# A change to a kernel

A Trainium2 kernel in Tile for eight cores. Each change is traced through the code before it is run; then its result is given, and at the end why.

## The inputs

From the reference program:

~~~python
kernel_name = 'mk_seq_postln_d1_jaxref_r4_feef26'
_drawn_inputs = setup_float32
def setup_float32(seed: int=0):
    np.random.seed(seed)
    _w = jnp.asarray
    def _L0_attn_setup():
        import jax, jax.numpy as jnp
        import numpy as np
        B, N, C = (8, 1024, 256)
        key = jax.random.key(0)
        k1, k2, k3 = jax.random.split(key, 3)
        x = jax.random.normal(k1, (B, N, C), dtype=jnp.float32)
        w_qkv = jax.random.normal(k2, (3 * C, C), dtype=jnp.float32) * C ** (-0.5)
        w_conv1 = jax.random.normal(k3, (C,), dtype=jnp.float32) * C ** (-0.5)
        return {'x': x, 'w_qkv': w_qkv, 'w_conv1': w_conv1}
    _L0_attn_in = _L0_attn_setup()
    def _L0_ffn_setup():
        import jax, jax.numpy as jnp
        import numpy as np
        D = 256
        H = 192
        E = 8
        K = 2
        NS = 2
        ROUTE_SCALE = 1.0
        def _gated_mlp(x, w1, w2):
            h = x @ w1.T
            y, g = jnp.split(h, 2, axis=-1)
            return y * jax.nn.silu(g) @ w2.T
        key = jax.random.key(0)
        ks = jax.random.split(key, 6)
        s = 0.02
        return {'x': jax.random.normal(ks[0], (2, 256, D), jnp.float32), 'gate_w': jax.random.normal(ks[1], (E, D), jnp.float32) * s, 'W1': jax.random.normal(ks[2], (E, 2 * H, D), jnp.float32) * s, 'W2': jax.random.normal(ks[3], (E, D, H), jnp.float32) * s, 'Ws1': jax.random.normal(ks[4], (2 * NS * H, D), jnp.float32) * s, 'Ws2': jax.random.normal(ks[5], (D, NS * H), jnp.float32) * s}
    _L0_ffn_in = _L0_ffn_setup()
    _d = {'L0_attn_x': _L0_attn_in['x'], 'L0_attn_w_qkv': _L0_attn_in['w_qkv'], 'L0_attn_w_conv1': _L0_attn_in['w_conv1'], 'L0_ffn_gate_w': _L0_ffn_in['gate_w'], 'L0_ffn_W1': _L0_ffn_in['W1'], 'L0_ffn_W2': _L0_ffn_in['W2'], 'L0_ffn_Ws1': _L0_ffn_in['Ws1'], 'L0_ffn_Ws2': _L0_ffn_in['Ws2']}
    _x0 = _d['L0_attn_x']
    _d['L0_attn_x'] = jax.random.normal(jax.random.fold_in(jax.random.key(0), 1), (2, 2048, 256), dtype=_x0.dtype)
    del _x0
    return _d
def setup_float32(seed=0):
    import zlib
    import numpy as np
    out = dict(_drawn_inputs(seed))
    spreads = {}
    factors = {'L0_ffn_gate_w': 8.0,
     'L0_ffn_W1': 8.0,
     'L0_ffn_W2': 8.0,
     'L0_ffn_Ws1': 2.875,
     'L0_ffn_Ws2': 2.794}
    for name, (base, spread) in spreads.items():
        noise = np.random.default_rng([zlib.crc32(name.encode()), seed]).standard_normal(out[name].shape)
        drawn = base * np.exp(spread * noise) if base else spread * noise
        out[name] = jnp.asarray(drawn.astype(out[name].dtype))
    for name, factor in factors.items():
        out[name] = (out[name] * factor).astype(out[name].dtype)
    return out
def setup_inputs():
    return {k: jnp.asarray(v).astype(jnp.bfloat16) for k, v in setup_float32(0).items()}
~~~

## The kernel

This version passes the check below.

~~~python
import ml_dtypes
import numpy as np
import concourse.tile as tile
from concourse import mybir
import concourse.bass as bass
import concourse.bass_isa as bass_isa
from concourse.replica_groups import get_cc_xor_peer_info
F32 = mybir.dt.float32
BF = mybir.dt.bfloat16
AF = mybir.ActivationFunctionType
ALU = mybir.AluOpType
AX = mybir.AxisListType
def input_shard_spec():
    return {
        "L0_attn_x": ("core_a", ("core_b", "hbm"), None),
        "L0_ffn_W1": (("core_a", "core_b"), None, "hbm"),
        "L0_ffn_W2": (("core_a", "core_b"), "hbm", None),
    }
def kernel(tc, ins, outs):
    nc = tc.nc
    x = ins["L0_attn_x"][:, :, :]
    wqkv = ins["L0_attn_w_qkv"][:, :]
    wc1 = ins["L0_attn_w_conv1"][:]
    gw = ins["L0_ffn_gate_w"]
    W1 = ins["L0_ffn_W1"]
    W2 = ins["L0_ffn_W2"]
    Ws1 = ins["L0_ffn_Ws1"][:, :]
    Ws2 = ins["L0_ffn_Ws2"][:, :]
    out = outs[0][:, :, :]
    NB = -1.0e30
    EPS = 1e-5
    tblnp = np.zeros((8, 128, 16), np.float32)
    for c in range(8):
        for q in range(8):
            own = (q // 4) == (c // 4)
            tblnp[c, :, q] = 0.0 if own else NB
            tblnp[c, :, 8 + q] = 1.0 if own else 0.0
    tbl_d = nc.inline_tensor(tblnp, name="own_sel_table")
    id_d = nc.inline_tensor(np.eye(128).astype(ml_dtypes.bfloat16), name="own_ident")
    from contextlib import ExitStack
    es = ExitStack()
    with es:
        cst = es.enter_context(tc.tile_pool(name="cst", bufs=1))
        wkl = es.enter_context(tc.tile_pool(name="wkl", bufs=12))
        dr = es.enter_context(tc.tile_pool(name="dr", bufs=1, space=bass.MemoryType.DRAM))
        wk = es.enter_context(tc.tile_pool(name="wk", bufs=10))
        pbig = es.enter_context(tc.tile_pool(name="pbig", bufs=4, space=bass.MemoryType.PSUM))
        pz = es.enter_context(tc.tile_pool(name="pz", bufs=1, space=bass.MemoryType.PSUM))
        psm = es.enter_context(tc.tile_pool(name="psm", bufs=2, space=bass.MemoryType.PSUM))
        ident = cst.tile([128, 128], BF, name="ident")
        cw = cst.tile([128, 2], BF, name="cw")
        x_sb = cst.tile([128, 4, 256], BF, name="x_sb")
        wq = cst.tile([128, 6, 256], BF, name="wq")
        wqv = wqkv.rearrange("(k p) d -> p k d", p=128)
        xv = x.flatten().rearrange("(p i d) -> p i d", p=128, i=4)
        nc.sync.dma_start(out=wq[:, 0:2, :], in_=wqkv[0:256, :].rearrange("(p k) d -> p k d", k=2))
        nc.scalar.dma_start(out=cw[:], in_=wc1.rearrange("(p k) -> p k", k=2))
        nc.sync.dma_start(out=x_sb[:, 0:2, :], in_=xv[:, 0:2, :])
        nc.sync.dma_start(out=x_sb[:, 2:4, :], in_=xv[:, 2:4, :])
        nc.sync.dma_start(out=ident[:], in_=id_d[:, :])
        nc.sync.dma_start(out=wq[:, 2:4, :], in_=wqv[:, 2:4, :])
        ws1n = cst.tile([128, 2, 768], BF, name="ws1n")
        w1n = cst.tile([128, 2, 384], BF, name="w1n")
        for e in range(2):
            nc.sync.dma_start(out=w1n[64 * e:64 * e + 64, :, :], in_=W1[e, :, :].rearrange("(s p j) d -> p s (j d)", s=2, p=64))
        nc.sync.dma_start(out=ws1n[:], in_=Ws1.rearrange("(s p j) d -> p s (j d)", s=2, p=128))
        nc.sync.dma_start(out=wq[:, 4:6, :], in_=wqv[:, 4:6, :])
        w2n = cst.tile([128, 2, 192], BF, name="w2n")
        ws2n = cst.tile([128, 2, 384], BF, name="ws2n")
        nc.sync.dma_start(out=ws2n[:], in_=Ws2.rearrange("(k p) h -> p k h", p=128))
        gpid = nc.gpsimd.partition_id()
        tbl = cst.tile([128, 16], F32, name="tbl")
        nc.gpsimd.dma_start(out=tbl[:], in_=tbl_d[:, :, :][bass.ds(gpid, 1), :, :].rearrange("o r f -> (o r) f"))
        gwn = cst.tile([128, 256], BF, name="gwn")
        nc.vector.memset(gwn[:], 0.0)
        nc.sync.dma_start(out=gwn[0:8, :], in_=gw[:, :])
        spid = nc.sync.partition_id()
        nc.scalar.preload_act_table_set("natural_log_exp_and_others")
        recv1 = cst.tile([128, 8, 2], F32, name="recv1")
        w1all = cst.tile([128, 8, 768], BF, name="w1all")
        w2all = cst.tile([128, 8, 384], BF, name="w2all")
        recvm = cst.tile([128, 8, 1], F32, name="recvm")
        recva = cst.tile([128, 8, 3], F32, name="recva")
        every = [cst.tile([128, 8, 256], BF, name="every%d" % i) for i in range(4)]
        cc = es.enter_context(tc.collective(
            replica_groups=[list(range(8))],
            shared_outs=[recv1[:], recvm[:], recva[:], w1all[:], w2all[:]] + [e[:] for e in every], sems=11))
        ET = mybir.EngineType
        es.enter_context(tc.manual_schedule(engines={ET.PE, ET.Activation, ET.DVE, ET.Pool}))
        ones = cst.tile([128, 512], BF, name="ones")
        nc.vector.memset(ones[:], 1.0)
        wd = cst.tile([128, 4, 128], BF, name="wd")
        nc.vector.memset(wd[:], 0.0)
        nhalf = cst.tile([128, 1], F32, name="nhalf")
        nc.vector.memset(nhalf[:], -0.5)
        om = cst.tile([128, 128], BF, name="om")
        nc.vector.memset(om[:], -1.0 / 256.0)
        dum = cst.tile([128, 1], F32, name="dum")
        nc.gpsimd.partition_all_reduce(dum[:], nhalf[:], 128, bass_isa.ReduceOp.max)
        warm = pz.tile([128, 512], F32, name="z1")
        for n in (512, 512, 512, 256):
            nc.tensor.matmul(warm[:, 0:n], lhsT=ones[:, 0:128], rhs=ones[:, 0:n], start=True, stop=True)
        def evac(dst, src, eng):
            if eng == "v":
                nc.vector.tensor_copy(dst, src)
            else:
                nc.scalar.copy(dst, src)
        def transposes(dst, blocks, eng):
            n = len(blocks)
            pt = pbig.tile([128, n, 128], BF, name="big")
            for i, b in enumerate(blocks):
                nc.tensor.transpose(pt[:, i, :b.shape[0]], b, ident[:b.shape[0], :b.shape[0]])
            evac(dst, pt[:], eng)
        xT = cst.tile([128, 2, 512], BF, name="xT")
        xcT = cst.tile([128, 2, 512], BF, name="xcT")
        wkT = cst.tile([128, 2, 2, 128], BF, name="wkT")
        wvT = cst.tile([128, 2, 2, 128], BF, name="wvT")
        gwT = cst.tile([128, 2, 8], BF, name="gwT")
        gwf = cst.tile([128, 2, 8], F32, name="gwf")
        gwc = cst.tile([128, 2, 2, 8], BF, name="gwc")
        ws1T = cst.tile([128, 2, 768], BF, name="ws1T")
        ws2T = cst.tile([128, 2, 384], BF, name="ws2T")
        w1m = cst.tile([128, 768], BF, name="w1m")
        w2m = cst.tile([128, 384], BF, name="w2m")
        def w1b(p, k, j, s):
            c = (3 * s + j) * 128
            return ws1T[:, k, c:c + 128] if p == 4 else w1all[:, 2 * p + k, c:c + 128]
        def w2b(p, j):
            c = 128 * j
            return ws2T[:, :, c:c + 128] if p == 4 else w2all[:, 2 * p:2 * p + 2, c:c + 128]
        yq = cst.tile([128, 15, 512], BF, name="yq")
        cy = cst.tile([128, 11], F32, name="cy")
        xs = cst.tile([128, 2, 512], BF, name="xs")
        order = [4, 0, 1, 2, 3]
        def u_wk(eng):
            transposes(wkT[:].rearrange("p a b c -> p (a b) c"),
                       [wq[:, 2 + kc, 128 * kd:128 * kd + 128] for kd in range(2) for kc in range(2)], eng)
        held = {}
        def u_ws1(s, eng):
            pt = pz.tile([128, 2, 384], BF, name="z0") if s else pbig.tile([128, 2, 384], BF, name="big")
            for kd in range(2):
                for j in range(3):
                    nc.tensor.transpose(pt[:, kd, 128 * j:128 * j + 128], ws1n[:, s, 256 * j + 128 * kd:256 * j + 128 * kd + 128], ident[:])
            held["ws1"] = pt
            if eng:
                evac(ws1T[:, :, 384 * s:384 * s + 384], pt[:], eng)
        def u_ws2():
            pt = pbig.tile([128, 2, 3, 128], BF, name="big")
            for kd in range(2):
                for j in range(3):
                    nc.tensor.transpose(pt[:, kd, j, :], ws2n[:, kd, :].rearrange("p (q j) -> p q j", j=3)[:, :, j], ident[:])
            held["ws2"] = pt
        def u_w1(s, eng):
            transposes(w1m[:, 384 * s:384 * s + 384].rearrange("p (b q) -> p b q", q=128),
                       [w1n[:, s, 128 * j:128 * j + 128] for j in range(3)], eng)
        def u_w2(eng):
            pt = pz.tile([128, 3, 128], BF, name="z1")
            for j in range(3):
                nc.tensor.transpose(pt[:, j, :], w2n[:].rearrange("p e (q j) -> p e q j", j=3)[:, :, :, j], ident[:])
            evac(w2m[:].rearrange("p (j d) -> p j d", j=3), pt[:], eng)
        LATE = {11, 12, 13, 14}
        BIAS = {10}
        ypt = {}
        def u_ym(n, ks=(0, 1)):
            p, j = order[n // 3], n % 3
            if 0 in ks:
                ypt[n] = pz.tile([128, 512], F32, name={11: "z1", 12: "z0"}[n]) if n in (11, 12) else pbig.tile([128, 512], F32, name="big")
            for k in ks:
                nc.tensor.matmul(ypt[n][:], lhsT=w1b(p, k, j, 0), rhs=(xs if n in LATE else xcT)[:, k, :], start=(k == 0), stop=(k == 1))
        def u_ye(n, eng):
            yp = ypt[n]
            if n in BIAS:
                nc.scalar.activation(yq[:, n, :], yp[:], AF.Identity, bias=cy[:, n:n + 1], scale=1.0)
            else:
                evac(yq[:, n, :], yp[:], eng)
        def u_y(n, eng):
            u_ym(n)
            u_ye(n, eng)
        st1 = cst.tile([128, 4, 6], F32, name="st1")
        mv1 = cst.tile([128, 4, 2], F32, name="mv1")
        vxe = cst.tile([128, 4], F32, name="vxe")
        def u_xst(i):
            nc.vector.bn_stats(st1[:, i, :], x_sb[:, i, :])
        def u_xagg():
            for i in range(4):
                nc.vector.bn_aggr(mv1[:, i, :], st1[:, i, :])
            nc.vector.tensor_scalar(vxe[:].unsqueeze(2), mv1[:, :, 1:2], EPS, None, op0=ALU.add)
        gps = []
        def u_gwt():
            gps.append(pbig.tile([128, 2, 128], BF, name="big"))
            for k in range(2):
                nc.tensor.transpose(gps[0][:, k, :], gwn[:, 128 * k:128 * k + 128], ident[:])
        def u_gw():
            nc.vector.tensor_copy(gwT[:], gps[0][:, :, 0:8])
        xgp = []
        def u_gwc1():
            gm_ps = psm.tile([128, 8], F32, name="sm")
            xgp.append(gm_ps)
            for k in range(2):
                nc.tensor.matmul(gm_ps[:], lhsT=om[:], rhs=gwT[:, k, :], start=(k == 0), stop=(k == 1))
        def u_gwc2():
            nc.vector.tensor_tensor(out=gwf[:], in0=gwT[:], in1=xgp[0][:].unsqueeze(1).to_broadcast([128, 2, 8]), op=ALU.add)
            nc.vector.tensor_copy(gwc[:, 0, :, :], gwf[:])
            nc.vector.tensor_tensor(out=gwc[:, 1, :, :], in0=gwf[:], in1=gwc[:, 0, :, :], op=ALU.subtract)
        def u_xg():
            xg_ps = pz.tile([128, 4, 2, 8], F32, name="z0")
            xgp.append(xg_ps)
            for i in range(4):
                for k in range(2):
                    nc.tensor.matmul(xg_ps[:, i, :, :], lhsT=xT[:, k, 128 * i:128 * i + 128], rhs=gwc[:, :, k, :],
                                     start=(i == 0 and k == 0), stop=False, skip_group_check=True)
        nwsb = cst.tile([128, 2], BF, name="nwsb")
        wvp = []
        def u_wv1():
            pt = pbig.tile([128, 2, 2, 128], BF, name="big")
            wvp.append(pt)
            for kd in range(2):
                for kc in range(2):
                    nc.tensor.transpose(pt[:, kd, kc, :], wq[:, 4 + kc, 128 * kd:128 * kd + 128], ident[:])
        def u_wv2():
            nc.scalar.copy(wvT[:], wvp[0][:])
        def u_wvm():
            nw_ps = psm.tile([128, 2], F32, name="sm")
            for kd in range(2):
                for kc in range(2):
                    nc.tensor.matmul(nw_ps[:, kd:kd + 1], lhsT=wq[:, 4 + kc, 128 * kd:128 * kd + 128], rhs=om[:, 0:1], start=(kc == 0), stop=(kc == 1))
            wvp.append(nw_ps)
        def u_wvm2():
            nc.vector.tensor_copy(nwsb[:], wvp[1][:])
        def u_xT(k, eng):
            transposes(xT[:, k, :].rearrange("p (b c) -> p b c", c=128), [x_sb[:, i, 128 * k:128 * k + 128] for i in range(4)], eng)
        kh = [(k, h) for k in range(2) for h in range(2)]
        def split(dst, src, scale=None):
            if scale is None:
                nc.vector.tensor_copy(dst[:, :, 0:1], src.unsqueeze(2))
                nc.vector.tensor_tensor(out=dst[:, :, 1:2], in0=src.unsqueeze(2), in1=dst[:, :, 0:1], op=ALU.subtract)
            else:
                nc.vector.tensor_scalar(dst[:, :, 0:1], src.unsqueeze(2), scale, None, op0=ALU.mult)
                nc.vector.scalar_tensor_tensor(out=dst[:, :, 1:2], in0=src.unsqueeze(2), scalar=scale, in1=dst[:, :, 0:1],
                                               op0=ALU.mult, op1=ALU.subtract)
        ub = psm.tile([128, 256], F32, name="sm")
        for k in range(2):
            nc.tensor.matmul(ub[:], lhsT=cw[:, k:k + 1].to_broadcast([128, 128]), rhs=wq[:, k, :], start=(k == 0), stop=(k == 1))
        agent = cst.tile([128, 4], F32, name="agent")
        scr = cst.tile([128, 4, 256], F32, name="scr")
        for i in range(4):
            nc.vector.tensor_tensor_reduce(out=scr[:, i, :], in0=x_sb[:, i, :], in1=ub[:], scale=1.0 / 16.0, scalar=0.0,
                                           op0=ALU.mult, op1=ALU.add, accum_out=agent[:, i:i + 1])
        u_xT(0, "a")
        u_xT(1, "a")
        u_wk("a")
        agb = cst.tile([128, 4, 2], BF, name="agb")
        split(agb, agent[:])
        scol_ps = psm.tile([128, 2], F32, name="sm")
        for k in range(2):
            for h in range(2):
                for i in range(4):
                    nc.tensor.matmul(scol_ps[:, k:k + 1], lhsT=x_sb[:, i, 128 * k:128 * k + 128], rhs=agb[:, i, h:h + 1],
                                     start=(i == 0 and h == 0), stop=(i == 3 and h == 1))
        u_xst(0)
        scol = cst.tile([128, 2, 2], BF, name="scol")
        split(scol, scol_ps[:])
        mn_ps = pz.tile([128, 512], F32, name="z1")
        for k in range(2):
            nc.tensor.matmul(mn_ps[:], lhsT=om[:], rhs=xT[:, k, :], start=(k == 0), stop=(k == 1))
        klp = psm.tile([128, 2], F32, name="sm")
        for c in range(2):
            for n, (k, h) in enumerate(kh):
                nc.tensor.matmul(klp[:, c:c + 1], lhsT=wkT[:, k, c, :], rhs=scol[:, k, h:h + 1], start=(n == 0), stop=(n == 3))
        kl_sb = cst.tile([128, 2], F32, name="kl_sb")
        nc.vector.tensor_copy(kl_sb[:], klp[:])
        inc1 = cc.remote_dma_broadcast_einops(recv1[:], kl_sb[:], remote_sem=cc.sems[0], repeat="R p f -> S p R f")
        cc.wait_inc(cc.sems[0], inc1, acquire=[recv1[:]])
        u_w1(0, "a")
        u_ws1(0, "a")
        u_wv1()
        u_wv2()
        u_w1(1, "a")
        def u_xc(k, lo=0, hi=512):
            nc.vector.tensor_tensor(out=xcT[:, k, lo:hi], in0=xT[:, k, lo:hi], in1=mn_ps[:, lo:hi], op=ALU.add)
        u_xc(0)
        u_xc(1, 0, 256)
        def send_w1(g):
            sl = slice(384 * g, 384 * g + 384)
            incw = cc.remote_dma_broadcast_einops(w1all[:, :, sl], w1m[:, sl], remote_sem=cc.sems[(7, 9)[g]], repeat="R p f -> S p R f")
            cc.wait_inc(cc.sems[(7, 9)[g]], incw, acquire=[w1all[:, :, sl]])
        def send_w2():
            incw2 = cc.remote_dma_broadcast_einops(w2all[:], w2m[:], remote_sem=cc.sems[8], repeat="R p f -> S p R f")
            cc.wait_inc(cc.sems[8], incw2, acquire=[w2all[:]])
        send_w1(0)
        klw = cst.tile([128, 2, 8], F32, name="klw")
        nc.vector.tensor_tensor(out=klw[:], in0=recv1[:].rearrange("p r c -> p c r"),
                                in1=tbl[:, 8:16].unsqueeze(1).to_broadcast([128, 2, 8]), op=ALU.mult)
        klc = cst.tile([128, 2], F32, name="klc")
        nc.vector.tensor_reduce(out=klc[:].unsqueeze(2), in_=klw[:], axis=AX.X, op=ALU.add)
        km1 = cst.tile([128, 1], F32, name="km1")
        nc.vector.tensor_reduce(out=km1[:], in_=klc[:], axis=AX.X, op=ALU.max)
        nc.vector.memset(w2n[:, 0, 0:1], 0.0)
        nc.sync.dma_start(out=w2n[:], in_=W2[:, :, :].rearrange("e p h -> p e h"))
        u_xc(1, 256, 512)
        kmx = cst.tile([128, 1], F32, name="kmx")
        nc.gpsimd.partition_all_reduce(kmx[:], km1[:], 128, bass_isa.ReduceOp.max)
        kld = cst.tile([128, 2], F32, name="kld")
        nc.vector.tensor_scalar(kld[:], klc[:], kmx[:], None, op0=ALU.subtract)
        u_ws1(1, None)
        u_ws2()
        u_ym(0, (0,))
        u_ym(1, (0,))
        u_ym(0, (1,))
        ecol = cst.tile([128, 2], F32, name="ecol")
        nc.scalar.activation(ecol[:], kld[:], AF.Exp)
        ecb = cst.tile([128, 2, 2], BF, name="ecb")
        split(ecb, ecol[:])
        u_xst(1)
        u_gwt()
        u_ye(0, "a")
        u_gw()
        b_ps = psm.tile([128, 3], F32, name="sm")
        for kd in range(2):
            for n, (k, h) in enumerate(kh):
                nc.tensor.matmul(b_ps[:, kd:kd + 1], lhsT=wq[:, 4 + k, 128 * kd:128 * kd + 128], rhs=ecb[:, k, h:h + 1], start=(n == 0), stop=(n == 3))
        for n, (k, h) in enumerate(kh):
            nc.tensor.matmul(b_ps[:, 2:3], lhsT=ones[:, 0:128], rhs=ecb[:, k, h:h + 1], start=(n == 0), stop=(n == 3))
        bb = cst.tile([128, 2, 2], BF, name="bb")
        split(bb, b_ps[:, 0:2])
        rin = cst.tile([128, 1], F32, name="rin")
        nc.vector.reciprocal(rin[:], b_ps[:, 2:3])
        u_ym(1, (1,))
        nc.vector.tensor_copy(ws2T[:], held["ws2"][:].rearrange("p k j d -> p k (j d)"))
        u_ye(1, "a")
        u_ym(2)
        l_ps = psm.tile([128, 4, 2], F32, name="sm")
        for i in range(4):
            for k in range(2):
                nc.tensor.matmul(l_ps[:, i, :], lhsT=xT[:, k, 128 * i:128 * i + 128], rhs=bb[:, k, :], start=(k == 0), stop=(k == 1))
        nc.scalar.copy(ws1T[:, :, 384:768], held["ws1"][:])
        lsum = cst.tile([128, 4], F32, name="lsum")
        nc.vector.tensor_reduce(out=lsum[:].unsqueeze(2), in_=l_ps[:], axis=AX.X, op=ALU.add)
        lm = cst.tile([128, 1], F32, name="lm")
        nc.vector.tensor_reduce(out=lm[:], in_=lsum[:], axis=AX.X, op=ALU.max)
        u_xst(2)
        gm = cst.tile([128, 1], F32, name="gm")
        nc.gpsimd.partition_all_reduce(gm[:], lm[:], 128, bass_isa.ReduceOp.max)
        nlm = cst.tile([128, 1], F32, name="nlm")
        nc.vector.tensor_scalar(nlm[:], gm[:], rin[:], -1.0, op0=ALU.mult, op1=ALU.mult)
        u_gwc1()
        u_gwc2()
        u_ym(3)
        u_ym(4)
        u_ye(2, "a")
        pf = cst.tile([128, 4], F32, name="pf")
        nc.scalar.activation(pf[:], lsum[:], AF.Exp, bias=nlm[:], scale=rin[:])
        u_w2("a")
        u_ym(5)
        pc = cst.tile([128, 4, 2], BF, name="pc")
        split(pc, pf[:])
        u_xst(3)
        incm = cc.remote_dma_broadcast_einops(recvm[:], nlm[:], remote_sem=cc.sems[1], repeat="R p f -> S p R f")
        cc.wait_inc(cc.sems[1], incm, acquire=[recvm[:]])
        u_ye(3, "a")
        u_ye(4, "a")
        yps = psm.tile([128, 3, 2], F32, name="sm")
        for k in range(2):
            for i in range(4):
                nc.tensor.matmul(yps[:, k, :], lhsT=x_sb[:, i, 128 * k:128 * k + 128], rhs=pc[:, i, :], start=(i == 0), stop=(i == 3))
        for i in range(4):
            nc.tensor.matmul(yps[:, 2, :], lhsT=ones[:, 0:128], rhs=pc[:, i, :], start=(i == 0), stop=(i == 3))
        avs = cst.tile([128, 3], F32, name="avs")
        nc.vector.tensor_reduce(out=avs[:].unsqueeze(2), in_=yps[:], axis=AX.X, op=ALU.add)
        inca = cc.remote_dma_broadcast_einops(recva[:], avs[:], remote_sem=cc.sems[2], repeat="R p f -> S p R f")
        cc.wait_inc(cc.sems[2], inca, acquire=[recva[:]])
        send_w1(1)
        send_w2()
        u_ye(5, "a")
        mm = cst.tile([128, 8], F32, name="mm")
        nc.vector.scalar_tensor_tensor(out=mm[:], in0=recvm[:].rearrange("p r o -> p (r o)"), scalar=-1.0, in1=tbl[:, 0:8], op0=ALU.mult, op1=ALU.add)
        nM = cst.tile([128, 1], F32, name="nM")
        nc.vector.tensor_reduce(out=nM[:], in_=mm[:], axis=AX.X, op=ALU.max, negate=True)
        wall = cst.tile([128, 8], F32, name="wall")
        nc.scalar.activation(wall[:], mm[:], AF.Exp, bias=nM[:], scale=1.0)
        u_wvm()
        u_xagg()
        u_y(6, "a")
        u_xg()
        u_y(7, "a")
        u_ym(8)
        u_ym(9, (0,))
        ycw = cst.tile([128, 3, 8], F32, name="ycw")
        nc.vector.tensor_tensor(out=ycw[:], in0=recva[:].rearrange("p r c -> p c r"),
                                in1=wall[:].unsqueeze(1).to_broadcast([128, 3, 8]), op=ALU.mult)
        yc = cst.tile([128, 3], F32, name="yc")
        nc.vector.tensor_reduce(out=yc[:].unsqueeze(2), in_=ycw[:], axis=AX.X, op=ALU.add)
        u_wvm2()
        yb = cst.tile([128, 2, 2], BF, name="yb")
        split(yb, yc[:, 0:2])
        ac_ps = psm.tile([128, 2], F32, name="sm")
        for c in range(2):
            for n, (k, h) in enumerate(kh):
                nc.tensor.matmul(ac_ps[:, c:c + 1], lhsT=wvT[:, k, c, :], rhs=yb[:, k, h:h + 1], start=(n == 0), stop=False)
            for k in range(2):
                nc.tensor.matmul(ac_ps[:, c:c + 1], lhsT=nwsb[:, k:k + 1].to_broadcast([128, 128]), rhs=yb[:, k, 0:1], start=False, stop=(k == 1))
        avcb = cst.tile([128, 2, 2], BF, name="avcb")
        rtot = cst.tile([128, 1], F32, name="rtot")
        nc.vector.reciprocal(rtot[:], yc[:, 2:3])
        split(avcb, ac_ps[:], rtot[:])
        avcol = cst.tile([128, 2], F32, name="avcol")
        nc.vector.tensor_scalar(avcol[:], ac_ps[:], rtot[:], None, op0=ALU.mult)
        def f_xs(k):
            nc.vector.tensor_scalar(xs[:, k, :], xcT[:, k, :], avcol[:, k:k + 1], None, op0=ALU.add)
        f_xs(0)
        u_ye(8, "a")
        u_ym(9, (1,))
        u_ym(10, (0,))
        q_ps = psm.tile([128, 20], F32, name="sm")
        for i in range(4):
            for k in range(2):
                nc.tensor.matmul(q_ps[:, i:i + 1], lhsT=xT[:, k, 128 * i:128 * i + 128], rhs=avcb[:, k, 0:1], start=(k == 0), stop=(k == 1))
        for k in range(2):
            nc.tensor.matmul(q_ps[:, 4:5], lhsT=avcb[:, k, 0:1].to_broadcast([128, 128]), rhs=avcb[:, k, 0:1], start=(k == 0), stop=(k == 1))
        var = cst.tile([128, 4], F32, name="var")
        nc.vector.scalar_tensor_tensor(out=var[:], in0=q_ps[:, 0:4], scalar=2.0 / 256.0, in1=vxe[:], op0=ALU.mult, op1=ALU.add)
        mva = cst.tile([128, 1], F32, name="mva")
        nc.vector.tensor_scalar(mva[:], q_ps[:, 4:5], 1.0 / 256.0, None, op0=ALU.mult)
        ev = cst.tile([128, 4], F32, name="ev")
        xgs = xgp[1]
        for k in range(2):
            nc.tensor.matmul(xgs[:], lhsT=avcb[:, k, 0:1].to_broadcast([128, 128]),
                             rhs=gwc[:, :, k, :].unsqueeze(1).to_broadcast([128, 4, 2, 8]), start=False, stop=False, skip_group_check=True)
            nc.tensor.matmul(xgs[:, :, 0, :], lhsT=avcb[:, k, 1:2].to_broadcast([128, 128]),
                             rhs=gwc[:, 0, k, :].unsqueeze(1).to_broadcast([128, 4, 8]), start=False, stop=(k == 1), skip_group_check=True)
        xga = cst.tile([128, 4, 8], F32, name="xga")
        nc.vector.tensor_reduce(out=xga[:], in_=xgs[:].rearrange("p i h g -> p i g h"), axis=AX.X, op=ALU.add)
        f_xs(1)
        lnv = cst.tile([128, 4], F32, name="lnv")
        nc.scalar.activation(lnv[:], var[:], AF.Ln, bias=mva[:], scale=1.0)
        R = cst.tile([128, 4], F32, name="R")
        nc.scalar.activation(R[:], lnv[:], AF.Exp, scale=-0.5)
        m8 = cst.tile([128, 4, 8], F32, name="m8")
        df = cst.tile([128, 4, 8], F32, name="df")
        dfr = cst.tile([128, 4, 8], F32, name="dfr")
        msk = cst.tile([128, 4, 8], F32, name="msk")
        for i in range(4):
            nc.vector.max(out=m8[:, i, :], in_=xga[:, i, :])
        dg = cst.tile([128, 4, 128], BF, name="dg")
        nc.vector.tensor_scalar(dg[:, 0, :], ident[:], R[:, 0:1], None, op0=ALU.mult)
        nc.vector.tensor_tensor(out=df[:], in0=xga[:], in1=m8[:, :, 0:1].to_broadcast([128, 4, 8]), op=ALU.subtract)
        u_ym(10, (1,))
        for n in range(11):
            p, j = order[n // 3], n % 3
            for k in range(2):
                nc.tensor.matmul(q_ps[:, 5 + n:6 + n], lhsT=w1b(p, k, j, 0), rhs=avcb[:, k, 0:1], start=(k == 0), stop=(k == 1))
        nc.scalar.activation(dg[:, 1, :], ident[:], AF.Copy, scale=R[:, 1:2])
        nc.vector.tensor_tensor(out=dfr[:], in0=df[:], in1=R[:].unsqueeze(2).to_broadcast([128, 4, 8]), op=ALU.mult)
        ex = cst.tile([128, 4, 8], F32, name="ex")
        u_ye(9, "a")
        nc.scalar.activation(ex[:], dfr[:], AF.Exp)
        nc.scalar.preload_act_table_set("silu_and_others")
        for i in range(2, 4):
            nc.vector.tensor_scalar(dg[:, i, :], ident[:], R[:, i:i + 1], None, op0=ALU.mult)
        sme = cst.tile([128, 4], F32, name="sme")
        Wball = cst.tile([128, 5, 512], BF, name="Wball")
        x1T = cst.tile([128, 2, 512], BF, name="x1T")
        def rbm(pool, name, h):
            rb = pool.tile([128, 256], F32, name=name)
            nc.tensor.matmul(rb[:], lhsT=ones[:, 0:128], rhs=dg[:, 2 * h:2 * h + 2, :].rearrange("p i t -> p (i t)"), start=True, stop=True)
            return rb
        def f_x1(k, h, rb):
            sl = slice(256 * h, 256 * h + 256)
            nc.vector.scalar_tensor_tensor(out=x1T[:, k, sl], in0=xcT[:, k, sl], scalar=avcol[:, k:k + 1], in1=rb[:],
                                           op0=ALU.add, op1=ALU.mult)
        u_ym(11, (0,))
        rb0 = rbm(psm, "sm", 0)
        nc.vector.tensor_copy(cy[:], q_ps[:, 5:16])
        f_x1(0, 0, rb0)
        nc.vector.tensor_reduce(out=sme[:], in_=ex[:], axis=AX.X, op=ALU.add)
        f_x1(1, 0, rb0)
        rb1 = rbm(psm, "sm", 1)
        u_ym(11, (1,))
        u_ym(12)
        FULL = {7, 8} | BIAS | LATE
        A, B, C = (0, 256, (0, 1)), (256, 128, (2,)), (384, 128, (3,))
        def zt(i):
            return zb[0][:, i, :] if i < 2 else zb[i - 1][:]
        s_t = {}
        a_t = {}
        def f_gm(P, ns, between=None):
            t0, T, _ = P
            L = len(ns)
            gp = pbig.tile([128, L, T], F32, name="big")
            for m, n in enumerate(ns):
                p, j = order[n // 3], n % 3
                if m and between:
                    between()
                for k in range(2):
                    nc.tensor.matmul(gp[:, m, :], lhsT=w1b(p, k, j, 1), rhs=x1T[:, k, t0:t0 + T], start=(k == 0), stop=(k == 1))
            return gp
        def f_gs(P, ns, gp):
            t0, T, _ = P
            L = len(ns)
            s = wkl.tile([128, 512], BF, name="s")
            s = s[:, :L * T].rearrange("p (l t) -> p l t", l=L)
            nc.scalar.activation(s, gp[:], AF.Silu)
            s_t[P, ns] = s
        def f_g(P, ns):
            f_gs(P, ns, f_gm(P, ns))
        t_t = {}
        def f_m(P, ns):
            t0, T, _ = P
            L = len(ns)
            s = s_t[P, ns]
            t1 = wkl.tile([128, 512], BF, name="t1")
            t1 = t1[:, :L * T].rearrange("p (l t) -> p l t", l=L)
            done = [n in FULL or P is not A for n in ns]
            if all(done):
                nc.vector.tensor_tensor(out=t1, in0=yq[:, ns[0]:ns[0] + L, t0:t0 + T], in1=s, op=ALU.mult)
            else:
                for m, n in enumerate(ns):
                    if done[m]:
                        nc.vector.tensor_tensor(out=t1[:, m, :], in0=yq[:, n, t0:t0 + T], in1=s[:, m, :], op=ALU.mult)
                    else:
                        nc.vector.scalar_tensor_tensor(out=t1[:, m, :], in0=yq[:, n, t0:t0 + T], scalar=cy[:, n:n + 1], in1=s[:, m, :],
                                                       op0=ALU.add, op1=ALU.mult)
            t_t[P, ns] = t1
            if ns[0] < 3:
                a_t[P, ns] = t1
        def f_w(P, ns, eng):
            t0, T, _ = P
            L = len(ns)
            a = wk.tile([128, 512], BF, name="a")
            a = a[:, :L * T].rearrange("p (l t) -> p l t", l=L)
            w0, w1 = ns[0] // 3, ns[-1] // 3
            wb = Wball[:, w0:w1 + 1, t0:t0 + T]
            if w0 == w1 and L > 1:
                wb = wb.to_broadcast([128, L, T])
            e = nc.gpsimd if eng == "p" else nc.vector
            e.tensor_tensor(out=a, in0=t_t[P, ns], in1=wb, op=ALU.mult)
            a_t[P, ns] = a
        def f_z(P, ns):
            a = a_t[P, ns]
            for m, n in enumerate(ns):
                p, j = order[n // 3], n % 3
                for c, i in enumerate(P[2]):
                    nc.tensor.matmul(zt(i).rearrange("p (k d) -> p k d", k=2), lhsT=a[:, m, 128 * c:128 * c + 128], rhs=w2b(p, j),
                                     start=False, stop=(n == 14), skip_group_check=True)
        def f_res(P):
            for c, i in enumerate(P[2]):
                for k in range(2):
                    nc.tensor.matmul(zt(i)[:, 128 * k:128 * k + 128], lhsT=xs[:, k, 128 * i:128 * i + 128], rhs=ident[:],
                                     start=(c == 0 and k == 0), stop=False, skip_group_check=True)
        rse = cst.tile([128, 4], F32, name="rse")
        wm = cst.tile([128, 4, 8], F32, name="wm")
        wt = cst.tile([8, 512], BF, name="wt")
        wt_d = dr.tile([2, 2048], BF, name="wt_d")
        def gate1():
            nc.vector.reciprocal(rse[:], sme[:])
            nc.vector.tensor_tensor(out=msk[:], in0=xga[:], in1=m8[:, :, 1:2].to_broadcast([128, 4, 8]), op=ALU.is_ge)
            nc.vector.tensor_tensor(out=wm[:], in0=ex[:], in1=rse[:].unsqueeze(2).to_broadcast([128, 4, 8]), op=ALU.mult)
            nc.vector.tensor_tensor(out=wd[:, :, 0:8], in0=wm[:], in1=msk[:], op=ALU.mult)
        def gate2():
            wt_ps = psm.tile([128, 512], BF, name="sm")
            for i in range(4):
                nc.tensor.transpose(wt_ps[:, 128 * i:128 * i + 128], wd[:, i, :], ident[:])
            return wt_ps
        def gate3(wt_ps):
            nc.vector.tensor_copy(wt[:], wt_ps[0:8, :])
            nc.sync.dma_start(out=wt_d[:, :].rearrange("h (p t) -> p h t", p=4), in_=wt[:])
            for p in (0, 2):
                for h in range(2):
                    nc.sync.dma_start(out=Wball[64 * h:64 * h + 64, 1 + p:3 + p, :].rearrange("q p t -> q (p t)"),
                                      in_=wt_d[h:h + 1, 512 * p:512 * p + 1024].to_broadcast([64, 1024]))
        t_st = cst.tile([128, 4, 6], F32, name="st2")
        mv2 = cst.tile([128, 4, 2], F32, name="mv2")
        ve2 = cst.tile([128, 4], F32, name="ve2")
        lv2 = cst.tile([128, 4], F32, name="lv2")
        r2 = cst.tile([128, 4], F32, name="r2")
        nmr = cst.tile([128, 4], F32, name="nmr")
        mine = [cst.tile([128, 256], BF, name="mine%d" % i) for i in range(4)]
        zcs = {}
        def ln_centre(i):
            zcs[i] = cst.tile([128, 256], F32, name="zc%d" % i)
            nc.vector.tensor_scalar(zcs[i][:], zt(i), mv2[:, i, 0:1], None, op0=ALU.subtract)
        outv = out.rearrange("b n d -> (b n d)").rearrange("(r p i d) -> p r i d", r=8, p=128, i=4)
        def ln_stats(P):
            for i in P[2]:
                nc.vector.bn_stats(t_st[:, i, :], zt(i))
            for i in P[2]:
                nc.vector.bn_aggr(mv2[:, i, :], t_st[:, i, :])
        def ln_pow(P):
            sl = slice(P[2][0], P[2][-1] + 1)
            L = len(P[2])
            if P is not A:
                nc.scalar.activation(lv2[:, sl], mv2[:, sl, 1], AF.Ln, bias=ev[:, sl], scale=1.0)
                nc.scalar.activation(r2[:, sl], lv2[:, sl], AF.Exp, scale=-0.5)
                return
            nc.vector.tensor_tensor(out=ve2[:, sl].unsqueeze(2), in0=mv2[:, sl, 1:2], in1=ev[:, sl].unsqueeze(2), op=ALU.add)
            nc.gpsimd.tensor_tensor(out=r2[:, sl], in0=ve2[:, sl], in1=nhalf[:].to_broadcast([128, L]), op=ALU.pow)
        def ln_nmr(P):
            sl = slice(P[2][0], P[2][-1] + 1)
            nc.vector.scalar_tensor_tensor(out=nmr[:, sl].unsqueeze(2), in0=mv2[:, sl, 0:1], scalar=-1.0, in1=r2[:, sl].unsqueeze(2), op0=ALU.mult, op1=ALU.mult)
        def ln_out(i, eng):
            if i == 2:
                nc.scalar.activation(mine[i][:], zcs[i][:], AF.Copy, scale=r2[:, i:i + 1])
            elif i == 3:
                nc.vector.tensor_scalar(mine[i][:], zcs[i][:], r2[:, i:i + 1], None, op0=ALU.mult)
            elif eng == "v":
                nc.vector.tensor_scalar(mine[i][:], zt(i), mv2[:, i, 0:1], r2[:, i:i + 1], op0=ALU.subtract, op1=ALU.mult)
            else:
                nc.scalar.activation(mine[i][:], zt(i), AF.Identity, bias=nmr[:, i:i + 1], scale=r2[:, i:i + 1])
        def ln_send(n0):
            sem = cc.sems[3 + n0]
            for arm in tc.SwitchCoreId([ET.Pool], n=128):
                me = arm.logical % 8
                base = arm.logical - me
                to = get_cc_xor_peer_info(arm.logical, me, node_id_4=arm.node_id_4)
                if me:
                    cc.remote_dma(every[n0][:, me, :], mine[n0][:], remote_sem=sem, pid=to.peer_pid,
                                  routing_id=to.peer_routing_id, dma_engine_mask=to.peer_dma_mask, local_sem=cc.sems[10])
                    if n0 == 3:
                        cc.wait_inc(cc.sems[10], 4 * bin(to.peer_dma_mask).count("1"), acquire_for_writing=[t[:] for t in mine], block_collective=True)
                else:
                    n = 0
                    for r in range(1, 8):
                        frm = get_cc_xor_peer_info(base + r, r, node_id_4=arm.node_id_4)
                        n += bin(frm.peer_dma_mask).count("1")
                    cc.wait_inc(sem, n, acquire=[every[n0][:]])
            with tc.If(spid == 0):
                nc.sync.dma_start(out=outv[:, 0, n0, :], in_=mine[n0][:])
                nc.sync.dma_start(out=outv[:, 1:8, n0, :], in_=every[n0][:, 1:8, :])
        def yadd(n, eng):
            e = nc.gpsimd if eng == "p" else nc.vector
            sl = slice(0 if n in FULL else 256, 512)
            e.tensor_scalar(yq[:, n, sl], yq[:, n, sl], cy[:, n:n + 1], None, op0=ALU.add)
        G = [(A, (0, 1)), (A, (2,)), (B, (0, 1, 2)), (C, (0, 1, 2))]
        G += [(A, (n, n + 1)) for n in range(3, 15, 2)]
        G += [(P, (n, n + 1, n + 2)) for P in (B, C) for n in range(3, 15, 3)]
        ENG = "    vvvpvv" + "ppvv" + "ppvv"
        g = lambda *q: [f_g(*G[i]) for i in q]
        m = lambda *q: [f_m(*G[i]) for i in q]
        w = lambda *q: [f_w(*G[i], ENG[i]) for i in q]
        z = lambda *q: [f_z(*G[i]) for i in q]
        yadd(7, "p")
        yadd(8, "p")
        for n in (0, 1, 2):
            yadd(n, "p")
        g(1)
        gate1()
        wtp = []
        gp0 = f_gm(*G[0], lambda: wtp.append(gate2()))
        f_gs(*G[0], gp0)
        gate3(wtp[0])
        m(1)
        g(4)
        u_ye(12, "a")
        g(5)
        m(0)
        g(6)
        u_ye(10, "a")
        zb = {0: pz.tile([128, 2, 256], F32, name="z0")}
        m(4)
        g(7)
        f_res(A)
        z(1, 0)
        u_ye(11, "a")
        zb[1] = pz.tile([128, 256], F32, name="z1")
        u_y(13, "a")
        m(5)
        g(8)
        f_x1(0, 1, rb1)
        f_x1(1, 1, rb1)
        m(6)
        g(9)
        m(7)
        w(4)
        u_y(14, "a")
        g(2)
        m(8)
        w(5)
        f_res(B)
        z(4)
        w(6, 7)
        for n in (6, 9):
            yadd(n, "p")
        m(9)
        g(3)
        z(5)
        m(2)
        nc.vector.tensor_scalar(ev[:], var[:], mva[:], EPS, op0=ALU.add, op1=ALU.mult)
        w(8)
        zb[2] = psm.tile([128, 256], F32, name="sm")
        f_res(C)
        g(10)
        z(6)
        w(9)
        m(3)
        for n in (3, 4, 5):
            yadd(n, "v")
        g(14)
        z(7)
        m(10)
        g(11)
        z(8)
        w(10)
        m(14)
        g(15)
        z(9)
        w(14)
        m(11)
        w(11)
        g(12)
        z(2)
        ln_stats(A)
        ln_pow(A)
        m(15)
        w(15)
        g(16)
        z(3)
        m(12)
        m(16)
        w(12)
        ln_nmr(A)
        g(13)
        z(10)
        ln_out(0, "a")
        w(16)
        g(17)
        z(11, 14, 12)
        ln_out(1, "a")
        nc.scalar.preload_act_table_set("natural_log_exp_and_others")
        ln_send(0)
        ln_send(1)
        m(13)
        w(13)
        m(17)
        w(17)
        z(13)
        ln_stats(B)
        ln_pow(B)
        z(15, 16, 17)
        ln_centre(2)
        ln_out(2, "a")
        ln_send(2)
        ln_stats(C)
        ln_pow(C)
        ln_centre(3)
        ln_out(3, "v")
        ln_send(3)
~~~

## The check

Each version is built for the chip and then run in the instruction-level simulator with its race detector on. The run must end, and the outputs must be finite and agree with the reference within bounds. A version can fail by a data race, a semaphore race, a deadlock, NaN or inf, wrong values, a read of memory that it has not written, or a refusal by the build. The simulator fills memory that was never written with NaN and refuses most reads of bytes that still belong to an earlier tile. Tile gives a tile its slot at its first write; tiles of one tag take their slots in the order in which the code first writes them, while other ready work may be reordered; a deadlock over slots is found when the kernel is built. The race detector takes semaphore waits and drains, with what follows from them, as order. Queue order serves between TensorE's matmuls and transposes, except in the row-tile case below; on another engine it does not order a compute instruction's write after an earlier compute instruction's read, whatever the distance. It also counts as data races, when nothing orders them, two engines on one PSUM bank and 32-partition quadrant, reads included; two matmuls from different row tiles of one tiling mode into one bank and quadrant; and two Pool instructions in which different Q7 cores both read or both write the same 16 partitions, the cores being counted from each operand's start partition. A wait on an engine's compute instruction covers its earlier compute instructions. Most reads of SBUF or PSUM bytes last written under another tensor's name are refused, padding included.

## Change 1, to the kernel above

~~~diff
--- before.py
+++ after.py
@@ -405,9 +405,10 @@
         split(avcb, ac_ps[:], rtot[:])
         avcol = cst.tile([128, 2], F32, name="avcol")
         nc.vector.tensor_scalar(avcol[:], ac_ps[:], rtot[:], None, op0=ALU.mult)
-        def f_xs(k):
-            nc.vector.tensor_scalar(xs[:, k, :], xcT[:, k, :], avcol[:, k:k + 1], None, op0=ALU.add)
-        f_xs(0)
+        def f_xs(k, h):
+            sl = slice(256 * h, 256 * h + 256)
+            nc.vector.tensor_scalar(xs[:, k, sl], xcT[:, k, sl], avcol[:, k:k + 1], None, op0=ALU.add)
+        f_xs(0, 0)
         u_ye(8, "a")
         u_ym(9, (1,))
         u_ym(10, (0,))
@@ -430,7 +431,7 @@
                              rhs=gwc[:, 0, k, :].unsqueeze(1).to_broadcast([128, 4, 8]), start=False, stop=(k == 1), skip_group_check=True)
         xga = cst.tile([128, 4, 8], F32, name="xga")
         nc.vector.tensor_reduce(out=xga[:], in_=xgs[:].rearrange("p i h g -> p i g h"), axis=AX.X, op=ALU.add)
-        f_xs(1)
+        f_xs(0, 1)
         lnv = cst.tile([128, 4], F32, name="lnv")
         nc.scalar.activation(lnv[:], var[:], AF.Ln, bias=mva[:], scale=1.0)
         R = cst.tile([128, 4], F32, name="R")
@@ -441,15 +442,16 @@
         msk = cst.tile([128, 4, 8], F32, name="msk")
         for i in range(4):
             nc.vector.max(out=m8[:, i, :], in_=xga[:, i, :])
-        dg = cst.tile([128, 4, 128], BF, name="dg")
-        nc.vector.tensor_scalar(dg[:, 0, :], ident[:], R[:, 0:1], None, op0=ALU.mult)
+        f_xs(1, 0)
         nc.vector.tensor_tensor(out=df[:], in0=xga[:], in1=m8[:, :, 0:1].to_broadcast([128, 4, 8]), op=ALU.subtract)
         u_ym(10, (1,))
         for n in range(11):
             p, j = order[n // 3], n % 3
             for k in range(2):
                 nc.tensor.matmul(q_ps[:, 5 + n:6 + n], lhsT=w1b(p, k, j, 0), rhs=avcb[:, k, 0:1], start=(k == 0), stop=(k == 1))
+        dg = cst.tile([128, 4, 128], BF, name="dg")
         nc.scalar.activation(dg[:, 1, :], ident[:], AF.Copy, scale=R[:, 1:2])
+        nc.vector.tensor_scalar(dg[:, 0, :], ident[:], R[:, 0:1], None, op0=ALU.mult)
         nc.vector.tensor_tensor(out=dfr[:], in0=df[:], in1=R[:].unsqueeze(2).to_broadcast([128, 4, 8]), op=ALU.mult)
         ex = cst.tile([128, 4, 8], F32, name="ex")
         u_ye(9, "a")
@@ -457,6 +459,7 @@
         nc.scalar.preload_act_table_set("silu_and_others")
         for i in range(2, 4):
             nc.vector.tensor_scalar(dg[:, i, :], ident[:], R[:, i:i + 1], None, op0=ALU.mult)
+        f_xs(1, 1)
         sme = cst.tile([128, 4], F32, name="sme")
         Wball = cst.tile([128, 5, 512], BF, name="Wball")
         x1T = cst.tile([128, 2, 512], BF, name="x1T")
@@ -470,7 +473,6 @@
                                            op0=ALU.add, op1=ALU.mult)
         u_ym(11, (0,))
         rb0 = rbm(psm, "sm", 0)
-        nc.vector.tensor_copy(cy[:], q_ps[:, 5:16])
         f_x1(0, 0, rb0)
         nc.vector.tensor_reduce(out=sme[:], in_=ex[:], axis=AX.X, op=ALU.add)
         f_x1(1, 0, rb0)
@@ -638,12 +640,13 @@
         m = lambda *q: [f_m(*G[i]) for i in q]
         w = lambda *q: [f_w(*G[i], ENG[i]) for i in q]
         z = lambda *q: [f_z(*G[i]) for i in q]
+        g(1)
+        gate1()
+        nc.vector.tensor_copy(cy[:], q_ps[:, 5:16])
         yadd(7, "p")
         yadd(8, "p")
         for n in (0, 1, 2):
             yadd(n, "p")
-        g(1)
-        gate1()
         wtp = []
         gp0 = f_gm(*G[0], lambda: wtp.append(gate2()))
         f_gs(*G[0], gp0)
~~~

### Trace

1. Hunks in order.
 - `f_xs(k)` becomes `f_xs(k, h)`, touching 256 columns of `xs[:, k, :]`; the first call is `f_xs(0, 0)`.
 - `f_xs(1)` after the `xga` reduce becomes `f_xs(0, 1)`.
 - `f_xs(1, 0)` follows the `max` loop; the `dg` tile and its slice 0 write move below the `q_ps` column loop, after the ACT write of slice 1.
 - `f_xs(1, 1)` follows `dg[:, 2:4]`.
 - `tensor_copy(cy[:], q_ps[:, 5:16])` leaves its place between `rb0` and `f_x1(0, 0, rb0)`.
 - `g(1)`, `gate1()` and that copy now precede the five Pool `yadd` calls. This touches psm tag "sm" (two slots), `cy` and `yq`.

2. Are all bytes of `xs` written before a read? `sl` is 0:256 for h=0 and 256:512 for h=1. The four calls give (0,0), (0,1), (1,0), (1,1): both k, all 512 columns, no call with the old signature left. The first readers are `u_ym(11, (0,))`, which takes `xs[:, 0, :]`, and `u_ym(11, (1,))`, then 12 and up; the last writer, `f_xs(1, 1)`, stands above `u_ym(11, (0,))`. `f_res` comes later still. Operands are bf16 SBUF with a [128,1] F32 scalar, as before. Coverage is complete.

3. Does `dg` lose a writer, or reach `rbm` late? Slice 1 is written by ACT, slice 0 by DVE, slices 2 and 3 by the loop, all above `rbm(psm, "sm", 0)`, which reads 0:2. `R` was written by ACT earlier. `df` needs `xga` and `m8`, both present. In DVE order, `f_xs(1, 0)`, `df`, `dg[:, 0, :]`, `dfr` wait on nothing issued later: `R` needs `lnv`, which needs `var` and `mva`, earlier DVE work. No cycle there.

4. Does anything read `cy` before its moved write? Readers are `yadd`, `u_ye(10, "a")` through its bias, and `f_m` for n outside FULL on pass A. Between the old and new places stand `f_x1`, `sme`, `rbm`, `u_ym(11)`, `u_ym(12)`, definitions, `g(1)` and `gate1()`. `f_gm` and `f_gs` use `x1T`, weights and Silu, no `cy`; `gate1` uses `sme`, `xga`, `ex`. The first `yadd(7, "p")` is below the copy, and `u_ye(10)` follows `g(6)`. The RAW edges are traced the right way round.

5. Can the longer life of `q_ps` starve tag "sm"? The order of first writes is `ac_ps`, `q_ps`, `rb0`, `rb1`, `wt_ps`, `zb[2]`. `ac_ps` ends at `avcol`, so `rb0` takes its slot while `q_ps` keeps the other. `rb1` is now written before `q_ps` has its last read. From a free pool, `rb1` takes the slot of `rb0` once `f_x1(1, 0, rb0)` is done; that DVE read needs only `rb0`, `xcT`, `avcol`.

6. If `rb1` instead had to take the slot of `q_ps`, would PE and DVE wait on each other? PE would stop at `rb1` until the `cy` copy. DVE would run `f_x1(0, 0)`, `sme`, `f_x1(1, 0)`, the four `gate1` operations, then the copy. None needs PE work after `rb1`: `ex` comes from ACT, whose `u_ye(9)` needs `u_ym(9)`, issued long before; the `q_ps` columns are also earlier on PE. The wait ends under either choice.

7. `wt_ps` next: its transposes sit inside `f_gm(*G[0], ...)`, after the copy in the code. `rb1` lives until `f_x1(1, 1, rb1)`, so `wt_ps` takes the remaining slot, freed by the `cy` copy or by `rb0`. Its transposes need `wd` from `gate1`, ahead on DVE. `gate3` empties it, so `zb[2]` later finds a slot. No deadlock.

8. Is the late read a PSUM bank conflict? `q_ps` has its own bank until release, and its last matmul is ordered before the copy by the tile dependency. The matmuls meanwhile go to `rb1`, the pz tiles and pbig tiles, all other banks.

9. The Pool calls: `yadd(7)`, `(8)`, 0, 1, 2 write separate `yq` rows from partition 0, each core keeping its own partitions. Rows 0 to 2 and 7, 8 were evacuated by ACT earlier; readers `m(1)`, `m(0)`, `m(7)`, `m(8)` come after. Tile supplies the waits. `gate1` and the yadds share no bytes.

10. Values are the same arithmetic on the same elements. The riskiest access is the postponed read of `q_ps[:, 5:16]` past `rb1`; it closes because `f_x1(1, 0, rb0)` and `gate1()` run on DVE without later PE work. The forecast is a pass, with slot handling the residual doubt.

Verdict before the run: it passes the check (chance of passing: 90 in 100).

### Result

The version passed the check.

## Why change 1 passed

A near version read memory that it had not written, or went out of bounds:

~~~text
concourse.bass_interp.WorkerFailure: Worker process crashed during simulation: 4 (exit code 1), 6 (exit code 1), 7 (exit code 1)
Worker 4 raised RuntimeError: Attempt to read data for sbuf tensor cy_184 (id: 42) accessed memory that's uninitialized
(The other workers' errors are in this exception's `raised`, and on stderr.)
~~~

From that version to this one:

~~~diff
--- before.py
+++ after.py
@@ -641,11 +641,11 @@
         w = lambda *q: [f_w(*G[i], ENG[i]) for i in q]
         z = lambda *q: [f_z(*G[i]) for i in q]
+        g(1)
+        gate1()
+        nc.vector.tensor_copy(cy[:], q_ps[:, 5:16])
         yadd(7, "p")
         yadd(8, "p")
         for n in (0, 1, 2):
             yadd(n, "p")
-        g(1)
-        gate1()
-        nc.vector.tensor_copy(cy[:], q_ps[:, 5:16])
         wtp = []
         gp0 = f_gm(*G[0], lambda: wtp.append(gate2()))
~~~

The change moves the only write of `cy`, `nc.vector.tensor_copy(cy[:], q_ps[:, 5:16])`, from before `f_x1(0, 0, rb0)` down to a place after `gate1()`. Every reader of `cy` must stay behind it in the code, because the dependency on a write is taken from what has been traced before the reader. The nearest readers are the five Pool calls `yadd(7, "p")`, `yadd(8, "p")` and `yadd(n, "p")` for 0, 1, 2, whose scalar is `cy[:, n:n + 1]`.

In the near version these calls stand above `nc.vector.tensor_copy(cy[:], q_ps[:, 5:16])`. They read `cy` with no writer before them, and the message names `cy_184` as uninitialized; it names no reader, but the first `yadd` calls are the likely ones. In this version the copy comes first, so each `yadd` waits for it. The later readers, `u_ye(10, "a")`, the `f_m` calls beginning with `m(1)` and the `yadd` calls for 6, 9, 3, 4 and 5, follow as well.

The longer life of `q_ps` in tag "sm" also holds: `rb1` can take the slot of `rb0` after `f_x1(1, 0, rb0)`, and nothing DVE runs up to the copy needs PE work issued after `rb1`.

On a chip. No chip run of this version is shown, and a pass in the simulator leaves that open.

The trace in hindsight. The forecast was right. Step 4 decided it: it lists the readers of `cy` and finds "The first `yadd(7, "p")` is below the copy", the exact order that the near version reverses. The final step ranked the late read of `q_ps` as the riskiest access, while the near version failed on `cy`; that is a ranking, and the slot argument itself holds. Step 2's count of four `f_xs` calls covering both k and 512 columns is right, as is step 5's order of "sm" tiles from `ac_ps` to `zb[2]`. Step 9 names wrong readers: by the list `G`, `m(7)` and `m(8)` read rows 9 to 12, while rows 7 and 8 are read by `m(6)`, `m(11)` and `m(15)`; and `m(1)` and `m(0)` read only columns 0:256 of rows 0 to 2, while the `yadd` calls write columns 256:512, which `m(2)` and `m(3)` read. All of these stand after the `yadd` calls, so the order that the step concludes still holds. The pass settles the slot doubt of steps 5 to 7 for the build; which slot `rb1` took is not shown.

To carry over. When a tile's only write is moved later in a Tile kernel, list every reader, including those inside helpers called in between, and check that each call stands after the write in the code.
